# Ordering of the accumulating expert-output gathers into X, and their per-tile load semaphores

A Trainium2 kernel in raw Bass, reviewed for correctness before it was run.

## The reference

~~~python
import numpy as np
import jax
import jax.numpy as jnp
def _softmax(x, axis=-1):
    return jax.nn.softmax(x, axis=axis)
def _gelu(x):
    return jax.nn.gelu(x, approximate=True)
def _silu(x):
    return jax.nn.silu(x)
def _sigmoid(x):
    return jax.nn.sigmoid(x)
def _layernorm(x, axis=-1, eps=1e-05):
    m = jnp.mean(x, axis=axis, keepdims=True)
    v = jnp.var(x, axis=axis, keepdims=True)
    return (x - m) / jnp.sqrt(v + eps)
def _scatter_add(tgt, idx, src, axis=0):
    return tgt.at[idx].add(src)
def _segment_sum(src, seg, n):
    return jax.ops.segment_sum(src, seg, n)
kernel_name = 'mk_flamingo_gated_d2_seqx_r4_778656'
def setup_inputs(seed: int=0):
    np.random.seed(seed)
    _w = jnp.asarray
    def _rec_inputs():
        import jax
        import jax.numpy as jnp
        _rk = jax.random.key(seed)
        x = 7.22e-05 + 1 * jax.random.normal(jax.random.fold_in(_rk, 1), (2, 1024, 256), jnp.float32)
        _lenS = 1024 - jax.random.randint(jax.random.fold_in(_rk, 7), (2,), 0, max(1, 1024 // 4) + 1, jnp.int32)
        _lenS2 = 77 - jax.random.randint(jax.random.fold_in(_rk, 8), (2,), 0, max(1, 77 // 4) + 1, jnp.int32)
        _ctx_1024P = jax.random.normal(jax.random.fold_in(_rk, 11), (2, 16, 256), jnp.float32)
        _ctx_1024c = jax.random.dirichlet(jax.random.fold_in(_rk, 511), 0.3 * jnp.ones((16,), jnp.float32), (2, 77))
        _ctx_1024t = jnp.einsum('bsk,bkd->bsd', _ctx_1024c, _ctx_1024P)
        _ctx_1024t = _ctx_1024t * jax.lax.rsqrt(jnp.mean(jnp.square(_ctx_1024t)) + 1e-12) * 0.953939
        ctx_1024 = 2.81802e-05 + 1.00001 * (_ctx_1024t + 0.3 * jax.random.normal(jax.random.fold_in(_rk, 611), (2, 77, 256), jnp.float32))
        _g = jax.random.normal(jax.random.fold_in(_rk, 9001), (2, 2), jnp.float32)
        _g = jnp.sign(_g) * jnp.maximum(jnp.abs(_g), 1.0) + (_g == 0) * 1.0
        g_xattn = _g[0]
        g_ffn = _g[1]
        return (x, ctx_1024, g_xattn, g_ffn)
    x, ctx_1024, g_xattn, g_ffn = _rec_inputs()
    def _L0_xattn_setup():
        import jax, jax.numpy as jnp
        import numpy as np
        B, NT, NM, C, H, FF = (8, 256, 512, 256, 8, 1024)
        def _ln(x, g, b):
            m = x.mean(-1, keepdims=True)
            v = jnp.mean((x - m) ** 2, axis=-1, keepdims=True)
            return (x - m) / jnp.sqrt(v + 1e-05) * g + b
        key = jax.random.key(seed)
        ks = jax.random.split(key, 8)
        w = lambda k, shape, s=0.02: jax.random.normal(k, shape, dtype=jnp.float32) * s
        return {'tgt': jax.random.normal(ks[0], (B, NT, C), dtype=jnp.float32), 'memory': jax.random.normal(ks[1], (B, NM, C), dtype=jnp.float32), 'qkv_w': w(ks[2], (3 * C, C)), 'qkv_b': jnp.zeros((3 * C,), jnp.float32), 'sa_out_w': w(ks[3], (C, C)), 'sa_out_b': jnp.zeros((C,), jnp.float32), 'in_proj_w': w(ks[4], (3 * C, C)), 'in_proj_b': jnp.zeros((3 * C,), jnp.float32), 'mha_out_w': w(ks[5], (C, C)), 'mha_out_b': jnp.zeros((C,), jnp.float32), 'lin1_w': w(ks[6], (FF, C)), 'lin1_b': jnp.zeros((FF,), jnp.float32), 'lin2_w': w(ks[7], (C, FF)), 'lin2_b': jnp.zeros((C,), jnp.float32), 'ln1_g': jnp.ones((C,), jnp.float32), 'ln1_b': jnp.zeros((C,), jnp.float32), 'ln2_g': jnp.ones((C,), jnp.float32), 'ln2_b': jnp.zeros((C,), jnp.float32), 'ln3_g': jnp.ones((C,), jnp.float32), 'ln3_b': jnp.zeros((C,), jnp.float32)}
    _L0_xattn_all = _L0_xattn_setup()
    _L0_xattn_in = {k: v for k, v in _L0_xattn_all.items() if k in ('qkv_w', 'qkv_b', 'sa_out_w', 'sa_out_b', 'in_proj_w', 'in_proj_b', 'mha_out_w', 'mha_out_b', 'lin1_w', 'lin1_b', 'lin2_w', 'lin2_b', 'ln1_g', 'ln1_b', 'ln2_g', 'ln2_b', 'ln3_g', 'ln3_b')}
    del _L0_xattn_all
    def _L0_ffn_setup():
        import jax, jax.numpy as jnp
        import numpy as np
        H = 256
        I = 128
        E = 8
        TOP_K = 2
        N_SHARED = 2
        SHARED_I = I * N_SHARED
        SCALE = 2.5
        NORM_TOPK = True
        B, S = (2, 256)
        def _swiglu(x, wg, wu, wd):
            g = x @ wg.T
            u = x @ wu.T
            return jax.nn.silu(g) * u @ wd.T
        key = jax.random.key(seed)
        ks = jax.random.split(key, 8)
        std = 0.02
        return {'hidden_states': jax.random.normal(ks[0], (B, S, H), jnp.float32), 'gate_weight': jax.random.normal(ks[1], (E, H), jnp.float32) * std, 'w_gate': jax.random.normal(ks[2], (E, I, H), jnp.float32) * std, 'w_up': jax.random.normal(ks[3], (E, I, H), jnp.float32) * std, 'w_down': jax.random.normal(ks[4], (E, H, I), jnp.float32) * std, 'ws_gate': jax.random.normal(ks[5], (SHARED_I, H), jnp.float32) * std, 'ws_up': jax.random.normal(ks[6], (SHARED_I, H), jnp.float32) * std, 'ws_down': jax.random.normal(ks[7], (H, SHARED_I), jnp.float32) * std}
    _L0_ffn_all = _L0_ffn_setup()
    _L0_ffn_in = {k: v for k, v in _L0_ffn_all.items() if k in ('gate_weight', 'w_gate', 'w_up', 'w_down', 'ws_gate', 'ws_up', 'ws_down')}
    del _L0_ffn_all
    def _L1_xattn_setup():
        import jax, jax.numpy as jnp
        import numpy as np
        B, N, M, D = (8, 512, 512, 256)
        key = jax.random.key(seed)
        k1, k2, k3, k4 = jax.random.split(key, 4)
        glorot = (2.0 / (D + D)) ** 0.5
        return {'text': jax.random.normal(k1, (B, N, D), dtype=jnp.float32), 'context': jax.random.normal(k2, (B, M, D), dtype=jnp.float32), 'We': jax.random.normal(k3, (D, D), dtype=jnp.float32) * glorot, 'W2': jax.random.normal(k4, (D, D), dtype=jnp.float32) * glorot}
    _L1_xattn_all = _L1_xattn_setup()
    _L1_xattn_in = {k: v for k, v in _L1_xattn_all.items() if k in ('We', 'W2')}
    del _L1_xattn_all
    def _L1_ffn_setup():
        import jax, jax.numpy as jnp
        import numpy as np
        DIM = 256
        def _reference_tuple_inner(x, W_r, W_k, W_v, mu_r, mu_k):
            B, T, C = x.shape
            x_prev = jnp.concatenate([jnp.zeros((B, 1, C), x.dtype), x[:, :-1, :]], axis=1)
            xr = mu_r * x + (1.0 - mu_r) * x_prev
            xk = mu_k * x + (1.0 - mu_k) * x_prev
            r = jax.nn.sigmoid(jnp.einsum('btc,dc->btd', xr, W_r))
            k = jnp.einsum('btc,dc->btd', xk, W_k)
            k_act = jnp.square(jax.nn.relu(k))
            out = r * jnp.einsum('btc,dc->btd', k_act, W_v)
            new_state = x[:, -1, :]
            return (out, new_state)
        key = jax.random.key(seed)
        ks = jax.random.split(key, 6)
        B, T, C = (8, 512, DIM)
        x = jax.random.normal(ks[0], (B, T, C), dtype=jnp.float32)
        s = 1.0 / np.sqrt(C)
        W_r = jax.random.uniform(ks[1], (C, C), jnp.float32, -s, s)
        W_k = jax.random.uniform(ks[2], (C, C), jnp.float32, -s, s)
        W_v = jax.random.uniform(ks[3], (C, C), jnp.float32, -s, s)
        mu_r = jax.random.uniform(ks[4], (C,), jnp.float32)
        mu_k = jax.random.uniform(ks[5], (C,), jnp.float32)
        return {'x': x, 'W_r': W_r, 'W_k': W_k, 'W_v': W_v, 'mu_r': mu_r, 'mu_k': mu_k}
    _L1_ffn_all = _L1_ffn_setup()
    _L1_ffn_in = {k: v for k, v in _L1_ffn_all.items() if k in ('W_r', 'W_k', 'W_v', 'mu_r', 'mu_k')}
    del _L1_ffn_all
    return {'x': x, 'ctx_1024': ctx_1024, 'g_xattn': g_xattn, 'g_ffn': g_ffn, 'L0_xattn_qkv_w': _L0_xattn_in['qkv_w'], 'L0_xattn_qkv_b': _L0_xattn_in['qkv_b'], 'L0_xattn_sa_out_w': _L0_xattn_in['sa_out_w'], 'L0_xattn_sa_out_b': _L0_xattn_in['sa_out_b'], 'L0_xattn_in_proj_w': _L0_xattn_in['in_proj_w'], 'L0_xattn_in_proj_b': _L0_xattn_in['in_proj_b'], 'L0_xattn_mha_out_w': _L0_xattn_in['mha_out_w'], 'L0_xattn_mha_out_b': _L0_xattn_in['mha_out_b'], 'L0_xattn_lin1_w': _L0_xattn_in['lin1_w'], 'L0_xattn_lin1_b': _L0_xattn_in['lin1_b'], 'L0_xattn_lin2_w': _L0_xattn_in['lin2_w'], 'L0_xattn_lin2_b': _L0_xattn_in['lin2_b'], 'L0_xattn_ln1_g': _L0_xattn_in['ln1_g'], 'L0_xattn_ln1_b': _L0_xattn_in['ln1_b'], 'L0_xattn_ln2_g': _L0_xattn_in['ln2_g'], 'L0_xattn_ln2_b': _L0_xattn_in['ln2_b'], 'L0_xattn_ln3_g': _L0_xattn_in['ln3_g'], 'L0_xattn_ln3_b': _L0_xattn_in['ln3_b'], 'L0_ffn_gate_weight': _L0_ffn_in['gate_weight'], 'L0_ffn_w_gate': _L0_ffn_in['w_gate'], 'L0_ffn_w_up': _L0_ffn_in['w_up'], 'L0_ffn_w_down': _L0_ffn_in['w_down'], 'L0_ffn_ws_gate': _L0_ffn_in['ws_gate'], 'L0_ffn_ws_up': _L0_ffn_in['ws_up'], 'L0_ffn_ws_down': _L0_ffn_in['ws_down'], 'L1_xattn_We': _L1_xattn_in['We'], 'L1_xattn_W2': _L1_xattn_in['W2'], 'L1_ffn_W_r': _L1_ffn_in['W_r'], 'L1_ffn_W_k': _L1_ffn_in['W_k'], 'L1_ffn_W_v': _L1_ffn_in['W_v'], 'L1_ffn_mu_r': _L1_ffn_in['mu_r'], 'L1_ffn_mu_k': _L1_ffn_in['mu_k']}
def reference(x, ctx_1024, g_xattn, g_ffn, L0_xattn_qkv_w, L0_xattn_qkv_b, L0_xattn_sa_out_w, L0_xattn_sa_out_b, L0_xattn_in_proj_w, L0_xattn_in_proj_b, L0_xattn_mha_out_w, L0_xattn_mha_out_b, L0_xattn_lin1_w, L0_xattn_lin1_b, L0_xattn_lin2_w, L0_xattn_lin2_b, L0_xattn_ln1_g, L0_xattn_ln1_b, L0_xattn_ln2_g, L0_xattn_ln2_b, L0_xattn_ln3_g, L0_xattn_ln3_b, L0_ffn_gate_weight, L0_ffn_w_gate, L0_ffn_w_up, L0_ffn_w_down, L0_ffn_ws_gate, L0_ffn_ws_up, L0_ffn_ws_down, L1_xattn_We, L1_xattn_W2, L1_ffn_W_r, L1_ffn_W_k, L1_ffn_W_v, L1_ffn_mu_r, L1_ffn_mu_k):
    import jax
    import jax.numpy as jnp
    def _L0_xattn_ref(tgt, memory, qkv_w, qkv_b, sa_out_w, sa_out_b, in_proj_w, in_proj_b, mha_out_w, mha_out_b, lin1_w, lin1_b, lin2_w, lin2_b, ln1_g, ln1_b, ln2_g, ln2_b, ln3_g, ln3_b):
        import jax, jax.numpy as jnp
        import numpy as np
        B, NT, NM, C, H, FF = (8, 256, 512, 256, 8, 1024)
        def _ln(x, g, b):
            m = x.mean(-1, keepdims=True)
            v = jnp.mean((x - m) ** 2, axis=-1, keepdims=True)
            return (x - m) / jnp.sqrt(v + 1e-05) * g + b
        Bx, N, Cx = tgt.shape
        qkv = tgt @ qkv_w.T + qkv_b
        q, k, v = jnp.split(qkv, 3, axis=-1)
        scores = jnp.einsum('bnc,bmc->bnm', q, k) * jnp.sqrt(jnp.float32(Cx))
        diag = jnp.eye(N, dtype=bool)
        scores = jnp.where(diag[None, :, :], scores, -jnp.inf)
        attn = jax.nn.softmax(scores, axis=-1)
        sa = jnp.einsum('bnm,bmc->bnc', attn, v) @ sa_out_w.T + sa_out_b
        x = _ln(tgt + sa, ln1_g, ln1_b)
        d = Cx // H
        wq, wk, wv = jnp.split(in_proj_w, 3, axis=0)
        bq, bk, bv = jnp.split(in_proj_b, 3, axis=0)
        qh = (x @ wq.T + bq).reshape(Bx, N, H, d).transpose(0, 2, 1, 3)
        kh = (memory @ wk.T + bk).reshape(Bx, -1, H, d).transpose(0, 2, 1, 3)
        vh = (memory @ wv.T + bv).reshape(Bx, -1, H, d).transpose(0, 2, 1, 3)
        a = jax.nn.softmax(jnp.einsum('bhnd,bhmd->bhnm', qh, kh) / jnp.sqrt(jnp.float32(d)), axis=-1)
        ca = jnp.einsum('bhnm,bhmd->bhnd', a, vh).transpose(0, 2, 1, 3).reshape(Bx, N, Cx)
        ca = ca @ mha_out_w.T + mha_out_b
        x = _ln(x + ca, ln2_g, ln2_b)
        ff = jax.nn.relu(x @ lin1_w.T + lin1_b) @ lin2_w.T + lin2_b
        return _ln(x + ff, ln3_g, ln3_b)
    def _L0_ffn_ref(hidden_states, gate_weight, w_gate, w_up, w_down, ws_gate, ws_up, ws_down):
        import jax, jax.numpy as jnp
        import numpy as np
        H = 256
        I = 128
        E = 8
        TOP_K = 2
        N_SHARED = 2
        SHARED_I = I * N_SHARED
        SCALE = 2.5
        NORM_TOPK = True
        B, S = (2, 256)
        def _swiglu(x, wg, wu, wd):
            g = x @ wg.T
            u = x @ wu.T
            return jax.nn.silu(g) * u @ wd.T
        b, s, h = hidden_states.shape
        x = hidden_states.reshape(-1, h)
        shared_out = _swiglu(x, ws_gate, ws_up, ws_down)
        logits = x.astype(jnp.float32) @ gate_weight.astype(jnp.float32).T
        scores = jax.nn.sigmoid(logits)
        topk_w, topk_idx = jax.lax.top_k(scores, TOP_K)
        if TOP_K > 1 and NORM_TOPK:
            topk_w = topk_w / (topk_w.sum(-1, keepdims=True) + 1e-20)
        topk_w = topk_w * SCALE
        onehot = jax.nn.one_hot(topk_idx, E, dtype=topk_w.dtype)
        combine = jnp.einsum('tk,tke->te', topk_w, onehot)
        g = jnp.einsum('th,eih->tei', x, w_gate)
        u = jnp.einsum('th,eih->tei', x, w_up)
        hmid = jax.nn.silu(g) * u
        y = jnp.einsum('tei,ehi->teh', hmid, w_down)
        routed_out = jnp.einsum('te,teh->th', combine, y)
        out = (routed_out + shared_out).reshape(b, s, h)
        return out
    def _L1_xattn_ref(text, context, We, W2):
        import jax, jax.numpy as jnp
        import numpy as np
        B, N, M, D = (8, 512, 512, 256)
        scores = jnp.einsum('bnd,bmd->bnm', text @ We, context)
        attn = jax.nn.softmax(scores, axis=1)
        res = jnp.einsum('bnm,bmd->bnd', attn, context)
        return res @ W2.T
    def _L1_ffn_ref(x, W_r, W_k, W_v, mu_r, mu_k):
        import jax, jax.numpy as jnp
        import numpy as np
        DIM = 256
        def _reference_tuple_inner(x, W_r, W_k, W_v, mu_r, mu_k):
            B, T, C = x.shape
            x_prev = jnp.concatenate([jnp.zeros((B, 1, C), x.dtype), x[:, :-1, :]], axis=1)
            xr = mu_r * x + (1.0 - mu_r) * x_prev
            xk = mu_k * x + (1.0 - mu_k) * x_prev
            r = jax.nn.sigmoid(jnp.einsum('btc,dc->btd', xr, W_r))
            k = jnp.einsum('btc,dc->btd', xk, W_k)
            k_act = jnp.square(jax.nn.relu(k))
            out = r * jnp.einsum('btc,dc->btd', k_act, W_v)
            new_state = x[:, -1, :]
            return (out, new_state)
        return _reference_tuple_inner(x, W_r, W_k, W_v, mu_r, mu_k)[0]
    x = x + jnp.tanh(g_xattn[0]) * _L0_xattn_ref(_layernorm(x, axis=-1), ctx_1024, L0_xattn_qkv_w, L0_xattn_qkv_b, L0_xattn_sa_out_w, L0_xattn_sa_out_b, L0_xattn_in_proj_w, L0_xattn_in_proj_b, L0_xattn_mha_out_w, L0_xattn_mha_out_b, L0_xattn_lin1_w, L0_xattn_lin1_b, L0_xattn_lin2_w, L0_xattn_lin2_b, L0_xattn_ln1_g, L0_xattn_ln1_b, L0_xattn_ln2_g, L0_xattn_ln2_b, L0_xattn_ln3_g, L0_xattn_ln3_b)
    x = x + jnp.tanh(g_ffn[0]) * _L0_ffn_ref(_layernorm(x, axis=-1), L0_ffn_gate_weight, L0_ffn_w_gate, L0_ffn_w_up, L0_ffn_w_down, L0_ffn_ws_gate, L0_ffn_ws_up, L0_ffn_ws_down)
    x = x + jnp.tanh(g_xattn[1]) * _L1_xattn_ref(_layernorm(x, axis=-1), ctx_1024, L1_xattn_We, L1_xattn_W2)
    x = x + jnp.tanh(g_ffn[1]) * _L1_ffn_ref(_layernorm(x, axis=-1), L1_ffn_W_r, L1_ffn_W_k, L1_ffn_W_v, L1_ffn_mu_r, L1_ffn_mu_k)
    return x
_drawn_inputs = setup_inputs
def setup_inputs(seed=0):
    import zlib
    import numpy as np
    out = dict(_drawn_inputs(seed))
    spreads = {'g_ffn': (-1.0, 0.6),
     'L0_xattn_qkv_b': (0.0, 0.603),
     'L0_xattn_sa_out_b': (0.0, 0.1),
     'L0_xattn_in_proj_b': (0.0, 0.521),
     'L0_xattn_mha_out_b': (0.0, 0.1),
     'L0_xattn_lin1_b': (0.0, 0.388),
     'L0_xattn_lin2_b': (0.0, 0.1),
     'L0_xattn_ln1_g': (1.0, 0.2),
     'L0_xattn_ln1_b': (0.0, 0.1),
     'L0_xattn_ln2_g': (1.0, 0.2),
     'L0_xattn_ln2_b': (0.0, 0.1),
     'L0_xattn_ln3_g': (1.0, 0.2),
     'L0_xattn_ln3_b': (0.0, 0.1)}
    factors = {'L0_ffn_gate_weight': 6.173,
     'L0_ffn_w_gate': 5.55,
     'L0_ffn_w_up': 5.457,
     'L0_ffn_w_down': 5.691,
     'L0_ffn_ws_gate': 6.693,
     'L0_ffn_ws_up': 6.694,
     'L0_ffn_ws_down': 6.794,
     'L1_ffn_W_r': 32.377,
     'L1_ffn_mu_r': 56.431,
     'L1_ffn_W_k': 3.73,
     'L1_ffn_W_v': 3.41,
     'L1_ffn_mu_k': 6.218}
    for name, (base, spread) in spreads.items():
        noise = np.random.default_rng([zlib.crc32(name.encode()), seed]).standard_normal(out[name].shape)
        drawn = base * np.exp(spread * noise) if base else spread * noise
        out[name] = jnp.asarray(drawn.astype(out[name].dtype))
    for name, factor in factors.items():
        out[name] = (out[name] * factor).astype(out[name].dtype)
    return out
~~~

## The kernel before

This version failed with a semaphore race:

~~~text
SemaphoreRace: DVE (I-6682) waits for semaphore $215 y_ld0 >= 32, which can be met by Pool (I-7604) (incremented it to 16), Pool (I-7619) (incremented it to 32) and also by Pool (I-7604) (incremented it to 16), Pool (I-7637) (incremented it to 48): on hardware the wait may pass after either.
~~~

Parts that the change does not touch are left out, as marked.

~~~python
from contextlib import ExitStack
import concourse.bass as bass
from concourse import mybir
F32 = mybir.dt.float32
F32R = mybir.dt.float32r
U32 = mybir.dt.uint32
I32 = mybir.dt.int32
ALU = mybir.AluOpType
ACT = mybir.ActivationFunctionType
AX = mybir.AxisListType
P = 128
B, S, D = 2, 1024, 256
KC = D // P
NT = B * S // P
CH = 512
TPC = CH // P
NCH = B * S // CH
TPB = S // P
M = 77
H, DH = 8, 32
HH = H // 2
HM = HH * M
NV = -(-H * M // P)
NW = -(-HM // P)
V_OFF = HM - (NV - NW) * P
FF, NF = 1024, 8
E, I = 8, 128
NS = 2
NU = E + NS
TOPK = 2
NPR = -(-(TOPK * S + E * (P - 1)) // (2 * P))
NTL = 2 * NPR
NPAIR = B * NPR
SPARE = NTL - TOPK * S // P
REG = (E * S + SPARE * P)
XROWS = B * REG
RW = D + 1
NSU = NS * NCH
EPS = 1e-5
ROUTE_SCALE = 2.5
(W_K, W_VM, W_V, W_SO, W_Q, W_O, W_E, W_2) = range(8)
(C_BV, C_BK, C_BVM, C_BQ, C_G1, C_G2, C_B2, C_MUR, C_MUK) = range(9)
NCOL = 9
(R_G1, R_G2, R_G3, R_B3, R_B1) = range(5)
NBC = 5
(BR_SO, BR_O, BR_F2, BR_B1, BR_B2) = range(5)
N_EXP = 2
LAG = 5
FFN_AT = {NT + 2: 0, NT + 3: 1, NT + 4: 2}
N_EARLY = len(FFN_AT)
FFN_ACT = {0: 0, 2: 1, 3: 2, 4: 3}
FFN_DVE = {1: 0, 3: 1, 4: 2, 5: 3}
NPART = 4
N_ACT = (2, 2, 0, 0)
TB, YB, SB, PB, CB, T2B = 0, 1, 2, 4, 6, 7
A0B, VWB, MB, VW1B, C2B, L1B = 4, 0, 2, 4, 3, 7
GB, LB, RB = 0, 6, 7
DBK = (2, 4, 2, 4)
HLAG = 2
SH_BANKS = ((0, 6), (1, 7), 2), ((4, 2), (5, 3), 6)
TA, TR = 2, 3
RANK_BANK = (6, 6, 0, 2)
EX_BANK, EG = (4, 5), (1, 6)
EY, EH = 0, 7
XLAG = 2
ROWS_BANK = (2, 2, 0, 0)
NORM_BANK = (2, 0, 0, 2)
SCORE_BANK = (2, 6)
OUT_BANK = (2, 2, 4, 2)
KB, RB2 = 6, 4
V_BANK = (2, 2, 0, 2)
# ... lines 72 to 92 left out
def build(nc, x, ctxT, gates, raw, cols, l1b, bcast, brow, w1, w2, gateT, gu, dn, rw, out):
    with ExitStack() as top:
        def sem(name):
            return top.enter_context(nc.semaphore(name))
        def sb(ctx, name, shape, dt=F32):
            return ctx.enter_context(nc.sbuf_tensor(name, shape, dt))
# ... lines 99 to 104 left out
        XT = pair(top, "XT", [P, KC, B * S])
        X = sb(top, "X", [P, NT, D])
# ... lines 107 to 152 left out
        with ExitStack() as stage_a:
            Mt = pair(stage_a, "Mt", [P, KC, D])
            A = pair(stage_a, "A", [P, B, KC, 2, HM])
            VW = pair(stage_a, "VW", [P, B, NV, D])
# ... lines 157 to 160 left out
            PT = pair(stage_a, "PT", [P, NV, P])
# ... lines 162 to 173 left out
        with ExitStack() as stage_c:
            with ExitStack() as late:
                XTL = pair(late, "XTL", [P, KC, S])
# ... lines 177 to 182 left out
            GU = pair(stage_c, "GU", [P, KC, 2 * E * I])
            DN = pair(stage_c, "DN", [P, E, D])
# ... lines 185 to 192 left out
            tsum = sb(stage_c, "tsum", [P, TPC])
            oh = sb(stage_c, "oh", [P, TOPK, TPC, E])
            mask = sb(stage_c, "mask", [P, TPC, E], F32R)
            run = sb(stage_c, "run", [P, E], F32R)
            run_f = sb(stage_c, "run_f", [P, E])
            rk = sb(stage_c, "rk", [P, TPC, E])
            slot_f = sb(stage_c, "slot_f", [P, TOPK, TPC])
            prod = sb(stage_c, "prod", [P, TOPK, TPC, E])
            slots = sb(stage_c, "slots", [P, TOPK, NT], U32)
            tw = sb(stage_c, "tw", [P, TOPK, NT])
            xw = sb(stage_c, "xw", [P, 8, 2])
            base_row = sb(stage_c, "base_row", [P, B, E])
# ... lines 205 to 233 left out
        PS = top.enter_context(nc.psum_tensor("PS", [P, 8, 512], F32))
        xs = nc.dram_tensor("xs", (XROWS, RW), F32, kind="Internal").ap()
        ys = nc.dram_tensor("ys", (XROWS, D), F32, kind="Internal").ap()
# ... lines 237 to 270 left out
        x_st = [sem(f"x_st{k}") for k in range(2)]
        y_ld = [sem(f"y_ld{k}") for k in range(4)]
        s_xr, s_rw, g_hi, g_moe, g_rw = (sem(n) for n in "s_xr s_rw g_hi g_moe g_rw".split())
        s_moe = [sem(f"s_moe{k}") for k in range(2)]
# ... lines 275 to 1361 left out
        def dve_route_best(dve, p):
# ... lines 1363 to 1374 left out
            dve.drain()
            dve.tensor_copy(idxf[:, :, 0:TOPK], idx8[:, :, 0:TOPK])
            dve.drain()
            for k in range(TOPK):
                dve.tensor_tensor(oh[:, k, :, :], iota[:, :].unsqueeze(1).to_broadcast([P, TPC, E]),
                                  idxf[:, :, k:k + 1].to_broadcast([P, TPC, E]), ALU.is_equal)
# ... lines 1381 to 1388 left out
        def dve_route_weights(dve, p):
# ... lines 1390 to 1392 left out
            dve.drain()
            for k in range(TOPK):
                dve.scalar_tensor_tensor(tw[:, k, p * TPC:(p + 1) * TPC], top8[:, :, k], tw_scale[:, 0:1], tsum[:, :],
                                         ALU.mult, ALU.mult)
        def dve_slots(dve, p):
# ... lines 1398 to 1401 left out
            dve.drain()
            for k in range(TOPK):
                dve.tensor_tensor(prod[:, k, :, :], oh[:, k, :, :], rk[:, :, :], ALU.mult)
            dve.drain()
# ... lines 1406 to 1533 left out
        def dve_c_stats(dve, p):
            k = c_cols(p)
            for t in range(TPC):
                dve.wait_ge(y_ld[t], 16 * TOPK * (p + 1))
                dve.bn_stats(stat[:, k + t, :], X[:, p * TPC + t, :])
            dve.drain()
# ... lines 1540 to 1684 left out
                for k in range(KC):
                    dve.wait_ge(e_xh, nth(c, k, KC + 1))
                    dve.tensor_tensor(xm_of(n, c)[1][:, k, :], xmix[c][n][:, k, :], f32(xm_of(n, c)[0][:, k, :]),
                                      ALU.subtract).then_inc(e_lk, 1)
        def dve_key(dve, c):
            for f in range(KC):
                dve.wait_ge(e_s, nth(c, f, KC))
                i_ = dve.tensor_tensor(sq_of(c)[:, f, :], sq_of(c)[:, f, :], sq_of(c)[:, f, :], ALU.mult)
            i_.then_inc(e_sq, 1)
        def dve_key_low(dve, c):
            dve.wait_ge(e_ah, nth(c))
            dve.tensor_tensor(xm_of(0, c)[1], sq_of(c)[:, :, :], f32(xm_of(0, c)[0]), ALU.subtract).then_inc(e_kl, 1)
        def dve_value(dve, c):
            r_ = rs_of(c)
            dve.wait_ge(e_vo, nth(c))
            dve.wait_ge(e_sg, nth(c))
            for q in range(2):
                dve.scalar_tensor_tensor(r_[:, q, :], PS[:, V_BANK[c] + q, :], tg[:, 3:4], r_[:, q, :],
                                         ALU.mult, ALU.mult).then_inc(e_m, 1)
                if c == NCH - 1:
                    dve_value_add(dve, c, q)
        def dve_value_add(dve, c, q):
            x2 = X[:, c * TPC + 2 * q:c * TPC + 2 * q + 2, :]
            dve.wait_ge(e_m, nth(c, q, 2))
            dve.tensor_tensor(x2, rs_of(c)[:, q, :].rearrange("p (a d) -> p a d", a=2), x2, ALU.add).then_inc(e_ol, 1)
        def dve_layer1(dve):
            dve_mix_low(dve, 0, 0)
            dve_mix(dve, 1, 0)
            dve_mix(dve, 1, 1)
            dve_mix_low(dve, 1, 0)
            dve_mix_low(dve, 1, 1)
            dve_key(dve, 0)
            dve_key_low(dve, 0)
            dve_c_stats(dve, 2)
            dve_key(dve, 1)
            dve_c_norm(dve, 2)
            dve_key_low(dve, 1)
            dve_c_rows(dve, 2)
            dve_value(dve, 0)
            dve_c_stats(dve, 3)
            dve_value(dve, 1)
            dve_c_norm(dve, 3)
            for q in range(2):
                dve_value_add(dve, 1, q)
            dve_l1_max(dve, 1, 0)
            dve_c_rows(dve, 3)
            dve_l1_max(dve, 1, 1)
            dve_l1_weights(dve, 1)
            dve_l1_out(dve, 2)
            dve_l1_stats(dve, 2)
            dve_l1_out(dve, 3)
            dve_l1_norm(dve, 2)
            dve_l1_stats(dve, 3)
            dve_mix(dve, 2, 0)
            dve_mix_low(dve, 2, 0)
            dve_mix(dve, 2, 1)
            dve_l1_norm(dve, 3)
            dve_mix_low(dve, 2, 1)
            dve_key(dve, 2)
            dve_key_low(dve, 2)
            dve_mix(dve, 3, 0)
            dve_mix_low(dve, 3, 0)
            dve_mix(dve, 3, 1)
            dve_mix_low(dve, 3, 1)
            dve_key(dve, 3)
            dve_key_low(dve, 3)
            dve_value(dve, 2)
            dve_value(dve, 3)
        @block.vector
        def _(dve):
            dve_setup(dve)
            dve_stage_a(dve)
            dve_stage_b(dve)
            dve_stage_c(dve)
            dve_layer1(dve)
        def pool_rsqrt(pool, k, n=1):
            return pool.tensor_tensor(rstd[:, k:k + n], var[:, k:k + n], half[:, 0:n], ALU.pow)
        def pool_ln0(pool, g):
            c4 = slice(g * TPC, (g + 1) * TPC)
            pool.wait_ge(stat0_set, g + 1)
            pool.tensor_tensor(rstd0[:, c4], var0[:, c4], rstd0[:, c4], ALU.pow)
            pool.drain()
            pool.tensor_tensor(nmr0[:, c4], mv0[:, c4, 0], rstd0[:, c4], ALU.mult)
            pool.drain()
            pool.tensor_scalar(nmr0[:, c4], nmr0[:, c4], -1.0, 0.0, ALU.mult, ALU.add)
            pool.drain()
            pool.sem_inc(ln0_set, 1)
        def pool_setup(pool):
            pool.memset(ident[:, :], 0.0)
            pool.memset(f32(ones[:, :]), 0.0)
            pool.memset(half[:, :], -0.5)
            pool.memset(zrow[:, :], 1.0)
            pool.memset(f32(allone[:, :]), 1.0)
            for n in range(2):
                pool.memset(Pm[n][:, :], 0.0)
                pool.memset(work[2 + n][:, :], 0.0)
            pool.memset(lay_v1[:, :, :], 0.0)
            pool.memset(f32(bias[:, :]), 0.0)
            pool.memset(f32(sbias[:, :, :, :]), 0.0)
            pool.memset(f32(b2row[:, :]), 0.0)
            pool.memset(rstd0[:, :], -0.5)
            for n in range(2):
                pool.memset(f32(gT[n][:, :, E:P]), 0.0)
            pool.iota(iota[:, :], [[1, E]], base=0, channel_multiplier=0, allow_small_or_imprecise_dtypes=True)
            pool.drain()
            pool.memset(f32(ones[0:1, :]), 1.0)
            pool.memset(f32(ones[32:33, :]), 1.0)
            pool.drain()
            pool.affine_select(out=ident[:, :], in_=ident[:, :], compare_op=ALU.not_equal, fill=1.0,
                               base=0, pattern=[[-1, P]], channel_multiplier=1)
            pool.affine_select(out=zrow[:, 0:P], in_=zrow[:, 0:P], compare_op=ALU.is_gt, fill=0.0,
                               base=0, pattern=[[1, P]], channel_multiplier=-1)
            pool.drain()
            pool.tensor_copy(tri[:, :], zrow[:, 0:P])
            pool.drain()
            pool.memset(zrow[:, :], 0.0)
            pool.drain()
            pool.sem_inc(const_set, 1)
            pool_ln0(pool, 0)
            pool.wait_ge(kv_sb, 1)
            for b in range(B):
                for dst, src in lay_copies(1, b, lay_v):
                    pool.tensor_copy(dst, src)
                pool.drain()
                pool.sem_inc(layv, 1)
            pool.wait_ge(ld_bc, 32)
            pool.wait_ge(ld_col, 16)
            pool.wait_ge(tanh_set, 1)
            for r_ in (R_G3, R_B3):
                pool.tensor_scalar(bc[:, r_, :], bc[:, r_, :], tg[:, 0:1], 0.0, ALU.mult, ALU.add)
            pool.tensor_scalar(mu1[:, :, 0:1], col[:, :, C_MUK:C_MUK + 1], -1.0, 1.0, ALU.mult, ALU.add)
            pool.tensor_scalar(mu1[:, :, 1:2], col[:, :, C_MUR:C_MUR + 1], -1.0, 1.0, ALU.mult, ALU.add)
            pool.tensor_scalar(tw_scale[:, :], tg[:, 2:3], ROUTE_SCALE, 0.0, ALU.mult, ALU.add)
            pool.wait_ge(ld_e, 32)
            pool.tensor_copy(gT[0][:, :, 0:E], gT_raw[:, :, :])
            pool.drain()
            pool.tensor_tensor(gT[1][:, :, 0:E], gT_raw[:, :, :], f32(gT[0][:, :, 0:E]), ALU.subtract)
        def pool_ffn_weights(pool, n):
            f2 = ffn_part(n)[2]
            pool.wait_ge(w_hi, nth(n))
            pool.tensor_tensor(W2[1][:, f2, :], w2raw[:, f2, :], f32(W2[0][:, f2, :]), ALU.subtract).then_inc(w2_lo, 1)
        def pool_a_step(pool, s, par):
            k0, k1 = ln12(s)
            if on(s, -1):
                pool.wait_ge(a_n1, nth(s - 1))
                pool.wait_ge(a_n0, nth(s - 1))
                pool.tensor_tensor(x_tile(s - 1), n1[(par + 1) % 2], bc[:, R_G1, :], ALU.mult).then_inc(a_g1, 1)
            if on(s, 0) or on(s, -4):
                pool.wait_ge(a_v, nth(s))
                if on(s, 0):
                    pool.wait_ge(a_n1, nth(s - 1))
                if on(s, -4):
                    pool.wait_ge(a_n2, nth(s - 5))
                pool_rsqrt(pool, k0, k1 - k0).then_inc(a_r, 1)
            if on(s, 0):
                pool.drain()
                pool.tensor_scalar(nmr[:, :], mv[:, 1, 0:1], rstd[:, 1:2], -1.0, ALU.mult, ALU.mult).then_inc(a_r1, 1)
            if on(s, -2):
                pool.wait_ge(a_rc, nth(s - 2))
                pn = Pm[par][:, 0:H * M].rearrange("p (h m) -> p h m", h=H)
                pool.tensor_tensor(pn, pn, rc[:, :].unsqueeze(2).to_broadcast([P, H, M]), ALU.mult).then_inc(a_p, 1)
            if on(s, -5):
                pool.wait_ge(a_n2, nth(s - 5))
                pool.tensor_tensor(x_tile(s - 5), n2[(par + 1) % 2], bc[:, R_G2, :], ALU.mult).then_inc(a_g2, 1)
        def pool_stage_a(pool):
            pool.wait_ge(setup_done, 1)
            for n in range(2):
                pool.memset(Pm[n][:, H * M:NV * P], 0.0)
            pool.drain()
            for s in range(-1, LAG + 1):
                pool_a_step(pool, s, s % 2)
                if s + 1 in range(1, NT // TPC):
                    pool_ln0(pool, s + 1)
                if s in FFN_ACT:
                    pool_ffn_weights(pool, FFN_ACT[s])
            with pool.Fori(LAG + 1, NT - 3, 2) as s:
                pool_a_step(pool, s, (LAG + 1) % 2)
                pool_a_step(pool, s + 1, LAG % 2)
            for s in range(NT - 2, NT + LAG):
                pool_a_step(pool, s, s % 2)
        def pool_dispatch(pool, p, k):
            if k == 0:
                pool.wait_ge(rt_sl, nth(p))
                pool.wait_ge(z_in, 32)
            else:
                pool.wait_ge(sc_x[p % 2], 128 * (p // 2) + 64)
            pool.tensor_copy(nrow[p % 2][:, :, D], tw[:, k, p * TPC:(p + 1) * TPC])
            pool.drain()
            for t in range(TPC):
                i = p * TPC + t
                pool.indirect_dma_start(
                    out=xs[:, :], out_offset=bass.IndirectOffsetOnAxis(ap=slots[:, k, i:i + 1], axis=0),
                    in_=nrow[p % 2][:, t, :], in_offset=None).then_inc(sc_x[p % 2], 16)
        def pool_gather(pool, p, k):
            if k == 0:
                pool.wait_ge(c_x, nth(p))
            for q in range(2):
                pool.wait_ge(x_st[q], 32 * (NPR // 2) * (p // 2 + 1))
            for t in range(TPC):
                i = p * TPC + t
                if k:
                    pool.wait_ge(y_ld[t], 16 * (TOPK * p + 1))
                pool.indirect_dma_start(
                    out=X[:, i, :], out_offset=None, in_=ys[:, :],
                    in_offset=bass.IndirectOffsetOnAxis(ap=slots[:, k, i:i + 1], axis=0),
                    compute_op=ALU.add).then_inc(y_ld[t], 16)
        def pool_residual(pool, c):
            pool.wait_ge(s_xr, 16 * (c + 1))
            pool.tensor_tensor(xr4[:, :, :], xr4[:, :, :],
                               bc[:, R_B3:R_B3 + 1, :].to_broadcast([P, TPC, D]), ALU.add).then_inc(b_m3, 1)
        def pool_b_tail(pool, p, f):
            if f == 0:
                pool.wait_ge(b_v3, nth1(p))
                pool_rsqrt(pool, 0, TPC).then_inc(b_r3, 1)
            if f == 2:
                pool.wait_ge(b_v4, nth1(p))
                pool_rsqrt(pool, 0, TPC).then_inc(b_r4, 1)
        def pool_split(pool, n):
            q = n % 2
            gu_, dn_, m = w_parts(n)
            cols_ = slice(m * 2 * I, (m + 1) * 2 * I)
            pool.wait_ge(g_hi, nth(n))
            pool.tensor_tensor(gu_[1][:, :, cols_], moe_raw[q][:, 0:KC, :], f32(gu_[0][:, :, cols_]), ALU.subtract)
            pool.tensor_tensor(dn_[1][:, m:m + 1, :], moe_raw[q][:, KC:KC + 1, :],
                               f32(dn_[0][:, m:m + 1, :]), ALU.subtract).then_inc(g_moe, 1)
        def pool_stage_b(pool):
            pool.wait_ge(a_c, nth(NT - 1))
            pool.wait_ge(a_l2, nth(NT - 1))
            pool.wait_ge(a_t2, nth(NT - 1))
            pool.iota(base_row[:, :, :], [[REG, B], [S, E]], base=0, channel_multiplier=0,
                      allow_small_or_imprecise_dtypes=True)
            pool.iota(thr[:, :], [[P, S // P]], base=0, channel_multiplier=0, allow_small_or_imprecise_dtypes=True)
            pool.iota(tile_row[:, :], [[P, NTL]], base=0, channel_multiplier=0, allow_small_or_imprecise_dtypes=True)
            pool.memset(tril[:, :, :], float(P))
            pool.drain()
            pool.affine_select(out=tril[:, :, :], in_=tril[:, :, :], compare_op=ALU.is_ge, fill=0.0,
                               base=0, pattern=[[1, E], [-1, E]], channel_multiplier=0)
            pool.drain()
            pool.sem_inc(route_set, 1)
            pool_residual(pool, 0)
            for n in range(4):
                pool_split(pool, n)
            for c in range(1, NCH):
                pool_b_tail(pool, c - 1, 0)
                pool_b_tail(pool, c - 1, 2)
                pool_split(pool, 2 * c + 2)
                if c > 1:
                    pool_dispatch(pool, c - 2, 0)
                pool_split(pool, 2 * c + 3)
                if c > 1:
                    pool_dispatch(pool, c - 2, 1)
                pool_residual(pool, c)
        def pool_rwkv_weights(pool, k):
            pool.wait_ge(b_g, nth1(NF * NCH - 1))
            pool.wait_ge(s_rw, 16 * (k + 1))
            hi, lo = (W1[n][:, k, 0:3 * D].rearrange("p (a d) -> p a d", a=3) for n in range(2))
            pool.tensor_copy(hi, moe_raw[0][:, :, :])
            pool.drain()
            pool.tensor_tensor(lo, moe_raw[0][:, :, :], f32(hi), ALU.subtract).then_inc(g_rw, 1)
        def pool_c_tail(pool, p):
            pool.wait_ge(c_v, nth(p))
            pool_rsqrt(pool, c_cols(p), TPC).then_inc(c_r, 1)
        def pool_stage_c(pool):
            pool_rwkv_weights(pool, 0)
            pool_b_tail(pool, NCH - 1, 0)
            pool_rwkv_weights(pool, 1)
            pool_b_tail(pool, NCH - 1, 2)
            for p in (NCH - 2, NCH - 1):
                for k in range(TOPK):
                    pool_dispatch(pool, p, k)
            pool_gather(pool, 0, 0)
            pool_gather(pool, 0, 1)
            pool_gather(pool, 1, 0)
            pool_c_tail(pool, 0)
            pool_gather(pool, 1, 1)
            pool_c_tail(pool, 1)
        def pool_l1_stats(pool, i):
            k0, n0_ = l_cols(i), TPC * (i % 2)
            pool.wait_ge(d_v, nth(i))
            if not N_ACT[i]:
                pool_rsqrt(pool, k0, TPC).then_inc(d_r, 1)
                return
            pool_rsqrt(pool, k0, TPC)
            pool.drain()
            pool.tensor_tensor(nm4[:, n0_:n0_ + TPC], mv[:, k0:k0 + TPC, 0], rstd[:, k0:k0 + TPC], ALU.mult)
            pool.drain()
            pool.tensor_scalar(nm4[:, n0_:n0_ + TPC], nm4[:, n0_:n0_ + TPC], -1.0, 0.0, ALU.mult, ALU.add).then_inc(d_r, 1)
        def pool_shift_start(pool, b):
            if b:
                pool.wait_ge(x_y, nth(NPAIR - 1))
            else:
                pool.wait_ge(b_x, nth1(NCH - 1))
                pool.wait_ge(b_lg, nth1(NCH - 1))
                pool.wait_ge(d_o, nth(1))
            for n in range(2):
                pool.memset(Bx[b][n][:, :, 0:1], 0.0)
            pool.drain()
            pool.sem_inc(e_z, 1)
        def pool_mix_low(pool, c):
            pool.wait_ge(e_xh, nth(c, KC, KC + 1))
            pool.tensor_tensor(xm_of(1, c)[1], xmix[c][1][:, :, :], f32(xm_of(1, c)[0]), ALU.subtract).then_inc(e_lg, 1)
        def pool_value(pool, c):
            for q in range(2):
                x2 = X[:, c * TPC + 2 * q:c * TPC + 2 * q + 2, :]
                pool.wait_ge(e_m, nth(c, q, 2))
                pool.tensor_tensor(x2, rs_of(c)[:, q, :].rearrange("p (a d) -> p a d", a=2), x2, ALU.add)\
                    .then_inc(e_o, 1)
        def pool_layer1(pool):
            pool_l1_stats(pool, 0)
            pool_l1_stats(pool, 1)
            pool_shift_start(pool, 0)
            pool_mix_low(pool, 0)
            pool_gather(pool, 2, 0)
            pool_gather(pool, 2, 1)
            pool_gather(pool, 3, 0)
            pool_c_tail(pool, 2)
            pool_gather(pool, 3, 1)
            pool_shift_start(pool, 1)
            pool_c_tail(pool, 3)
            pool.wait_ge(c_n, nth(3))
            pool_value(pool, 0)
            pool_l1_stats(pool, 2)
            pool_l1_stats(pool, 3)
            pool_value(pool, 2)
        @block.gpsimd
        def _(pool):
            pool_setup(pool)
            pool_stage_a(pool)
            pool_stage_b(pool)
            pool_stage_c(pool)
            pool_layer1(pool)
        def sp_expert(sp, n, q):
            sp.wait_ge(g_moe, nth(n - 2))
            for k in range(KC):
                sp.dma_start(moe_raw[q][:, k, :], guv[:, k, bass.ds(n, 1), :]).then_inc(s_moe[q], 16)
            sp.dma_start(moe_raw[q][:, KC, :], dnv[:, bass.ds(n, 1), :]).then_inc(s_moe[q], 16)
        def sp_residual(sp, c):
            sp.dma_start(xr4[:, :, :], xv[:, bass.ds(c * TPC, TPC), :]).then_inc(s_xr, 16)
        def sp_rwkv(sp, k):
            sp.wait_ge(g_moe, nth(NU - 1))
            if k:
                sp.wait_ge(g_rw, nth(k - 1))
            sp.dma_start(moe_raw[0][:, :, :], rwv[k]).then_inc(s_rw, 16)
        def sp_pair_rows(sp, n, rows):
            sp.wait_ge(rt_map, nth(n // NPR))
            i = 2 * (n % NPR)
            rows += nc.values_load_multi_w_load_instructions(
                row_i[0:1, n // NPR, i:i + 2], engines=[mybir.EngineType.SP], min_val=0, max_val=XROWS - P,
                skip_runtime_bounds_check_because="the tile table is clamped to this range when it is written")[1]
        def sp_dispatched(sp, b):
            for q in range(2):
                sp.wait_ge(sc_x[q], 128 * (b + 1))
        def sp_x_rows(sp, n, rows):
            sp.wait_ge(x_l, nth(n - 4))
            for h in range(2):
                sp.dma_start(xr[n % 4][:, h, :], xs[bass.ds(rows[2 * n + h], P), :]).then_inc(x_ld[n % 4], 16)
        def sp_x_out(sp, n, rows):
            sp.wait_ge(x_ye, nth(n))
            for h in range(2):
                sp.dma_start(ys[bass.ds(rows[2 * n + h], P), :], yt[n % 2][:, h, :]).then_inc(x_st[n % 2], 16)
        @block.sync
        def _(sp):
            for s_ in from_one_b:
                sp.sem_inc(s_, 1)
            sp.dma_start(ctx_sb[:, :, :], ctxT.rearrange("(k p) n -> p k n", p=P)).then_inc(ld_kv, 16)
            sp.dma_start(rawA[:, :, 0:2 * D], rawv[:, :, 0:2 * D]).then_inc(ld_kv, 16)
            sp.dma_start(X[:, 0:TPC, :], xv[:, 0:TPC, :]).then_inc(ld_x0, 16)
            sp.dma_start(rawA[:, :, 2 * D:4 * D], rawv[:, :, 2 * D:4 * D]).then_inc(ld_m, 16)
            sp.dma_start(ntile[0:1, :, :], brow[0:4, :].rearrange("(a n) d -> a n d", a=1)).then_inc(ld_m, 16)
            sp.dma_start(ztile[0:1, 3, :], brow[4:5, :]).then_inc(ld_m, 16)
            sp.dma_start(rawA[:, :, 4 * D:6 * D], rawv[:, :, 4 * D:6 * D]).then_inc(ld_q, 16)
            sp.dma_start(X[:, TPC:, :], xv[:, TPC:, :]).then_inc(ld_x, 16)
            sp.dma_start(rawA[:, :, 6 * D:8 * D], rawv[:, :, 6 * D:8 * D]).then_inc(ld_e, 16)
            sp.dma_start(gT_raw[:, :, :], gateT.rearrange("(k p) n -> p k n", p=P)).then_inc(ld_e, 16)
            sp.dma_start(w1raw[:, :, :], w1.rearrange("(k p) n -> p k n", p=P)).then_inc(ld_w1, 16)
            sp.dma_start(b1col[:, :], l1b).then_inc(ld_w1, 16)
            sp.dma_start(w2raw[:, :, :], w2.rearrange("p (f d) -> p f d", f=NF)).then_inc(ld_w1, 16)
            for n in range(2):
                sp_expert(sp, n, n)
            sp.wait_ge(setup_done, 1)
            for rows_, w_ in ((xs, RW), (ys, D)):
                sp.dma_start(rows_.rearrange("(p r) d -> p r d", p=P),
                             zrow[:, 0:w_].unsqueeze(1).to_broadcast([P, XROWS // P, w_])).then_inc(z_in, 16)
            sp.wait_ge(a_g2, nth(NT - 1))
            sp.wait_ge(a_c, nth(NT - 1))
            sp.wait_ge(a_l2, nth(NT - 1))
            sp_residual(sp, 0)
            for n in range(2, 4):
                sp_expert(sp, n, n % 2)
            for c in range(1, NCH):
                sp_expert(sp, 2 * c + 2, 0)
                sp.wait_ge(b_x, nth1(c - 1))
                sp_residual(sp, c)
                sp_expert(sp, 2 * c + 3, 1)
            sp_rwkv(sp, 0)
            sp.wait_ge(b_d, nth1(NF * NCH - 1))
            rows = []
            for n in range(4):
                sp_pair_rows(sp, n, rows)
            sp.wait_ge(z_in, 32)
            sp_dispatched(sp, 0)
            for n in range(NPR):
# ... lines 2087 to 2114 left out
def kernel(**inputs):
# ... lines 2116 to 2143 left out
    aps = [nc.dram_tensor(k, v.shape, mybir.dt.from_np(v.dtype), kind="ExternalInput").ap()
           for k, v in arrays.items()]
    out = nc.dram_tensor("out", (B * S, D), F32, kind="ExternalOutput").ap()
# ... lines 2147 to 2150 left out
~~~

## The change

After the routed experts have stored their rows to `ys`, Pool gathers each token's two rows and accumulates them into the residual tile `X[:, i, :]`, one indirect DMA per tile and per choice `k`. Each tile position `t` in a chunk has its own semaphore `y_ld[t]`, so DVE can start `bn_stats` on a tile as soon as both of its rows have landed. The change makes every gather on a semaphore wait for the full count of all earlier gathers on it, across chunks as well as within one. For p = 0 and p = 2, the first gather of chunk p+1 can still be issued before the statistics tail of chunk p.

~~~diff
--- before.py
+++ after.py
@@ -1881,10 +1881,9 @@
             for q in range(2):
                 pool.wait_ge(x_st[q], 32 * (NPR // 2) * (p // 2 + 1))
             for t in range(TPC):
                 i = p * TPC + t
-                if k:
-                    pool.wait_ge(y_ld[t], 16 * (TOPK * p + 1))
+                pool.wait_ge(y_ld[t], 16 * (TOPK * p + k))
                 pool.indirect_dma_start(
                     out=X[:, i, :], out_offset=None, in_=ys[:, :],
                     in_offset=bass.IndirectOffsetOnAxis(ap=slots[:, k, i:i + 1], axis=0),
                     compute_op=ALU.add).then_inc(y_ld[t], 16)
~~~

## The check

The check is the build for the chip, then a run in the instruction-level simulator with its race detector on. The run must end, and the outputs must be finite and agree with the reference within bounds. The ways it can end:

A. it passes
B. a data race: two accesses to the same memory (SBUF, PSUM or DRAM) that nothing orders, a PSUM bank conflict among them
C. a semaphore race: a wait that different increments can meet, or an increment or clear that is not ordered with a wait and can change what the wait sees
D. deadlock or hang: instructions wait on each other for ever, whether the build finds the cycle, the simulator stops, or the run times out
E. NaN or inf turns up in an output or on the way
F. wrong values: finite, but they differ from the reference by more than the check allows
G. a read of memory that was never written or still holds another tile's data, or an access out of bounds
H. the build refuses the kernel: no space, an operand or instruction that the hardware rules do not allow, or a check of the builder such as low-precision accumulation
I. the chip stops the program with an error

## The review, before the run

**The reported race.** `y_ld[t]` is raised only by `pool_gather`, by 16 each time. The order is (0,0), (0,1), (1,0), (1,1), (2,0), (2,1), (3,0), (3,1), so it ends at 128. DVE waits for `16 * TOPK * (p + 1)`, which is 32, 64, 96 and 128.

Before the change, (1,0) did not wait for (0,1). Its 16 could therefore complete the 32 that DVE takes to mean chunk 0. The Trainium skill's page "DMA: Bandwidth & Descriptors" says that DMAs on one queue are not ordered at completion, and that the increment is a sum of per-engine counts. Pool program order was no substitute for a wait.

**After the change.** The wait is `16 * (TOPK * p + k)`: 0, 16, 32, 48, 64, 80, 96, 112 over the eight gathers. Each equals the total of all earlier gathers on that `t`. At most one increment per semaphore is then in flight, so each threshold has exactly one set of increments that meets it. DVE's 32 can come only from (0,0)+(0,1). Its 64, 96 and 128 follow the same pattern.

**Wait for zero.** (0,0) waits for `>= 0`, which holds at once. `pool_a_step` appears to produce similar trivial waits through `nth(s - 1)` at s = 0, so a build refusal is unlikely.

**Deadlock.** The new waits depend only on DMAs that Pool has already issued. Gather (1,0) precedes `pool_c_tail(pool, 0)`, and its `c_x` wait must not need that tail. The earlier message shows I-7637 raising `y_ld0` to 48. That is (1,0), so `c_x` for chunk 1 does not need the tail. Gather (3,0) before `pool_c_tail(pool, 2)` has the same shape. `dve_layer1` shows no residual work between `dve_c_stats(dve, 2)` and `dve_c_norm(dve, 2)` that would produce `c_x` for chunk 3.

**Data in X.** The two accumulates on one tile are separated by the k = 1 wait, so no addition is lost. DVE reads `X[:, p * TPC + t, :]` only after both have landed. Different p touch different tiles, so gather (1,0) may run under the statistics of chunk 0.

**ys and x_st.** NPR = ceil(3064/256) = 12 and NPAIR = 24. Each `x_st[q]` gets 6 pairs × 2 stores × 16 = 192 per batch. The gather waits for `32 * (NPR // 2) * (p // 2 + 1)`, which is 192 then 384; the counts agree. Pair 12 must not add to `x_st[0]` before pair 10 has finished. Reuse of `yt[n % 2]` should enforce this, but the evacuation code is not shown.

**Dispatch counts.** Each call adds 4 × 16 = 64 to `sc_x[p % 2]`. The k = 1 waits are 64 and 192, and SP waits for 128 and 256. For p = 2, k = 0 there is no direct wait for 128. Both the rewrite of `nrow[0]` and the clean meaning of SP's 128 rest on `rt_sl`, through whichever engine refilled `nrow`. That chain is hidden and untouched, and the dispatches precede the gathers that the earlier run reached.

**Layouts, space, numerics.** No operand, shape, tile or bank changes. Accumulation order per tile stays k = 0 then k = 1.

**Least trust.** The later layer-1 part deserves least trust, from gather (2,0) to the final `pool_value`. The earlier failure may have hidden it, and much of its ACT and PE side is not visible. `X` chunk 0 is updated by `pool_value(pool, 0)` only after the wait on `c_n` for chunk 3. Those are distinct tiles, with `e_m` ordering the inputs.

The visible fault is closed for all four chunks and all four semaphores. The remaining risk lies in code that the change does not touch.

Chances: A 74%, B 6%, C 7%, D 3%, E 1%, F 6%, G 1%, H 1%, I 1%.

Forecast: A.

## The result

The version passed the check. It also gave the right result on a Trainium2 chip.

## Why

**The fault that the earlier run names.** Only `pool_gather` raises `y_ld[t]` in the printed code, by 16 per call. The calls come in the order (0,0), (0,1), (1,0), and so on up to (3,1), where the pair is (p, k). The message lists I-7604, I-7619 and I-7637 raising `y_ld0` to 16, 32 and 48. Counting calls for t = 0, these are gathers (0,0), (0,1) and (1,0).

Under `if k:` the gather (1,0) had no `y_ld` wait, so it and (0,1) could be in flight together once (0,0) had landed. DVE's `dve.wait_ge(y_ld[t], 16 * TOPK * (p + 1))` with p = 0 asks for 32, which (0,0) plus (1,0) could meet while (0,1) was still adding into `X[:, 0, :]`. `bn_stats` would then read a tile without all of its second row. As far as the printed lines show, 96 was open to gather (3,0) in the same way, since it stands before `pool_c_tail(pool, 2)`. Gather (2,0) comes after `pool_c_tail(pool, 1)`, which waits on `c_v` for chunk 1 before it takes that chunk's `rstd`. If the omitted `c_v` increment follows that chunk's statistics, DVE had already passed 64 by then, and 64 was not open to (2,0).

**Why the new line closes it.** `pool.wait_ge(y_ld[t], 16 * (TOPK * p + k))` takes the values 0, 16, 32, 48, 64, 80, 96 and 112. Each is the full total of the earlier gathers on that semaphore. Pool therefore never has two gathers on one `y_ld[t]` outstanding, and each DVE threshold has one possible history. The before and after differ in this wait alone, and the race report is gone, so the runs decide this point.

**The additions.** Both gathers of a tile use `compute_op=ALU.add` on the same bytes. The k = 1 wait, present before and kept by the new formula, makes the second wait for the first. The Trainium skill's "DMA: Bandwidth & Descriptors" says that an accumulate may lose another write that lands between its read and its write.

**No cycle.** Gathers (0,0), (0,1) and (1,0) stand in that order in `pool_stage_c`, before `pool_c_tail(pool, 0)`. The new wait in (1,0) is on a DMA that Pool has already issued, and DVE's work is not part of it. The same holds for (2,0) in `pool_layer1`, after (1,1) in `pool_stage_c`. The first gather waits for zero, which the build and the run accepted.

**The store side.** NPR is 12, so each `x_st[q]` gets 6 pairs of two stores per batch, 192 in all. The gather waits for 192 and then 384. The pass shows that the detector found no second way to meet 192; which line keeps a later pair's store away is in omitted code.

**Small slips that would break it (not run).** `16 * (TOPK * p + k + 1)` would make each gather wait for its own increment, and Pool would stop at the first. `16 * TOPK * p` would drop the wait between the two accumulates of a tile and leave them unordered. Guarding with `if p:` would leave (0,1) free to run beside (0,0).

**What stays open.** The old code with its race was not shown giving wrong values; only the detector's report is known. The time that the added wait costs is not shown. The order of `sc_x` across chunks and the refill of `nrow` seem to rest on `rt_sl`, whose producer is omitted, so for them the pass is the only evidence.

## On a chip

A simulator pass does not exercise every completion order that hardware may show, since each DMA raises its semaphore from up to 16 engines that finish independently, as the Trainium skill's DMA page states. Here the waits ask for the full total of all earlier gathers, so by the code that order cannot matter on `y_ld`, and the version also gave the right result on a Trainium2 chip. How often or under which timings it ran there is not shown.

## The review in hindsight

The forecast was right. The deciding step was listing the eight gather waits, "0, 16, 32, 48, 64, 80, 96, 112", and noting that "Each equals the total of all earlier gathers on that `t`", so each DVE threshold has one set of increments that meets it. Using I-7637 from the earlier message to show that gather (1,0) is reached without the statistics tail was a sound use of a run.

Two supports were thinner. The wait for zero was excused by what `nth(s - 1)` "appears" to give, although that helper is not printed. For gather (3,0) the review argued from the absence of a `c_x` producer between two visible calls, while the producer itself is omitted. The pass settles both without confirming either argument.

## What to carry to other kernels

When several DMAs in flight raise one counting semaphore, program order on the issuing engine does not say whose increment comes first. Where a wait asks for less than the total that can be in flight, one cure is to wait, before each issue, for the full total of all earlier DMAs on that semaphore, across loop trips as well as within one, and another is to give each DMA that can be in flight at the same time its own semaphore; one semaphore per tile position, as `y_ld[t]` was, did not do that across chunks. Write out the wait of every trip beside the cumulative total, and check that it never includes the DMA's own increment.
